# A change to a kernel

A Trainium2 kernel in raw Bass. Each change is traced through the code before it is run; then its result is given, and at the end why.

## The inputs

The reference program's inputs, by name, type and shape:

~~~text
x: float32 [32, 128, 512]
cond_1024: float32 [32, 512]
L0_cond_Wx: float32 [512, 2048]
L0_cond_Wh: float32 [512, 2048]
L0_cond_b: float32 [2048]
L1_cond_W_z: float32 [512, 512]
L1_cond_U_z: float32 [512, 512]
L1_cond_C_z: float32 [512, 512]
L1_cond_b_z: float32 [512]
L1_cond_W_r: float32 [512, 512]
L1_cond_U_r: float32 [512, 512]
L1_cond_C_r: float32 [512, 512]
L1_cond_b_r: float32 [512]
L1_cond_W: float32 [512, 512]
L1_cond_U: float32 [512, 512]
L1_cond_C: float32 [512, 512]
L1_cond_b: float32 [512]
~~~

## The kernel

This version passes the check below. Parts that the changes do not touch are left out, as marked.

~~~python
import concourse.bass as bass
from concourse import mybir
from contextlib import ExitStack
def lstm_then_gru(nc, x, cond, wx, wh, b0, w_z, u_z, c_z, b_z, w_r, u_r, c_r, b_r, w_h, u_h, c_h, b_h, out):
    f32 = mybir.dt.float32
    f16 = mybir.dt.float16
    bf16 = mybir.dt.bfloat16
    i32 = mybir.dt.int32
    ALU = mybir.AluOpType
    ACT = mybir.ActivationFunctionType
    AX = mybir.AxisListType
    B, T, D = x.shape
    P = 128
    K = D // P
    J = P // B
    GL, GG = 4, 3
    U = 8
    LAG = 1
    FL, F = 4, 8
    Q = 4
    NG = T // Q
    HI, LO = 0, 1
    PASSES = [(HI, HI), (HI, LO), (LO, HI)]
    FW = 36
    NL = 4
    SLAB = 2048
    assert T % U == 0 and J == K == 4 and U == 2 * Q and F == 2 * Q and FL == Q == NL and FW % Q == 0
    EXPONENT = 0x7F800000
    TOP = 14
    DOWN = 32
    LEAST = 2.0 ** (-2 * (16 + DOWN))
    HALF_BITS = float((129 + 2 * DOWN) << 22)
    def inverse_bits(n):
        return float((2 * 127 + n) << 23)
    def natural(a, t, count=Q):
        return a[:, t:t + count, :].rearrange("b t (k j p) -> j b (t k) p", k=K, j=J)
    with ExitStack() as ctx:
        def sbuf(name, shape, dt=f32):
            return ctx.enter_context(nc.sbuf_tensor(name, shape, dt))
        def psum(name, shape, dt=f32):
            return ctx.enter_context(nc.psum_tensor(name, shape, dt))
        def sem(name):
            return ctx.enter_context(nc.semaphore(name))
        wx2 = sbuf("wx2", [P, 2, K, GL * D], f16)
        wh2 = sbuf("wh2", [P, 2, K, GL * D], f16)
        w12 = sbuf("w12", [P, 2, K, GG, D], f16)
        u12 = sbuf("u12", [P, 2, K, GG, D], f16)
        stage = sbuf("stage", [P, 6, SLAB])
        sums = sbuf("sums", [P, 2 * K + 2 * GG])
        raw = sbuf("raw", [P, 2], bf16)
        ones16 = sbuf("ones16", [P, B], bf16)
        ones = sbuf("ones", [P, P])
        names = ["a_wx", "a_wh", "a_w", "a_u", "dummy", "larger", "inv_larger"]
        cols = sbuf("cols", [P, len(names)])
        col = {name: cols[:, n:n + 1] for n, name in enumerate(names)}
        powers = sbuf("powers", [P, 4])
        factors = sbuf("factors", [P, 4])
        undo = sbuf("undo", [P, 2])
        base = sbuf("base", [P, 2, 3])
        sc = sbuf("sc", [P, 2, 6])
        def a_x(r): return sc[:, r, 0:1]
        def a_h(r): return sc[:, r, 1:2]
        def r_l(r): return sc[:, r, 2:3]
        def a_y(r): return sc[:, r, 3:4]
        def a_g(r): return sc[:, r, 4:5]
        def r_g(r): return sc[:, r, 5:6]
        term0 = sbuf("term0", [P, GL, P])
        term1 = sbuf("term1", [P, GG * P])
        x_nat = sbuf("x_nat", [P, 2, Q * P])
        xT = sbuf("xT", [P, 2, Q * P])
        x2T = sbuf("x2T", [P, 2, 2, Q * P], f16)
        gates = sbuf("gates", [P, GL * P])
        ifo = gates[:, 0:3 * P]
        tg_cell = sbuf("tg_cell", [P, 2 * P])
        cell = tg_cell[:, P:2 * P]
        ig_fc = sbuf("ig_fc", [P, 2 * P])
        tanh_c = sbuf("tanh_c", [P, P])
        h_nat = sbuf("h_nat", [P, P])
        hT = sbuf("hT", [P, 2, P])
        h2T = sbuf("h2T", [P, 2, P], f16)
        h0T = sbuf("h0T", [P, P])
        yT = sbuf("yT", [P, Q, P])
        y_scaled = sbuf("y_scaled", [P, 2, P])
        y2T = sbuf("y2T", [P, Q, 2, P], f16)
        zr = sbuf("zr", [P, 2 * P])
        rg = sbuf("rg", [P, P])
        rgT = sbuf("rgT", [P, P])
        rg2T = sbuf("rg2T", [P, 2, P], f16)
        keep = sbuf("keep", [P, P])
        cand = sbuf("cand", [P, P])
        zc = sbuf("zc", [P, P])
        g_nat = sbuf("g_nat", [P, P])
# ... lines 93 to 96 left out
        oT, o_nat = o_area[:, 0].rearrange("p r (q c) -> p r q c", q=Q), o_area[:, 1]
        ps_l = [psum(f"ps_l{n}", [P, GL * P]) for n in range(NL)]
        ps_g = [psum(f"ps_g{n}", [P, GL * P]) for n in range(2)]
        ps_c = psum("ps_c", [P, GL * P])
        ps_fifth = ps_c
        ps_squares = ps_c[:, GG * P:GG * P + 2 * K + 2 * GG]
        ps_bound = psum("ps_bound", [P, GL * P])
        h0_in = sem("h0_in")
        x_in = [sem(f"x_in{n}") for n in range(2)]
        wx_in = [sem(f"wx_in{k}") for k in range(K)]
        wh_in = [sem(f"wh_in{k}") for k in range(K)]
        w1_in = [sem(f"w1_in{g}") for g in range(GG)]
        u1_in = [sem(f"u1_in{g}") for g in range(GG)]
        c1_in = [sem(f"c1_in{g}") for g in range(GG)]
        bias0_in = sem("bias0_in")
        bias1_in = sem("bias1_in")
        out_done = [sem(f"out_done{n}") for n in range(2)]
        zeroed = sem("zeroed")
        table_up = sem("table_up")
        wx_squares, wh_squares, w1_squares, u1_squares = (sem(f"{n}_squares") for n in ("wx", "wh", "w1", "u1"))
        squares_ps = sem("squares_ps")
        link_done = sem("link_done")
        wx_scale, wh_scale, w1_scale, u1_scale = (sem(f"{n}_scale") for n in ("wx", "wh", "w1", "u1"))
        wx_hi, wh_hi, w1_hi, u1_hi = (sem(f"{n}_hi") for n in ("wx", "wh", "w1", "u1"))
        wx_split, wh_split, w1_split, u1_split = (sem(f"{n}_split") for n in ("wx", "wh", "w1", "u1"))
        h0T_done = sem("h0T_done")
        cond_ps = sem("cond_ps")
        again_in = sem("again_in")
# ... lines 125 to 137 left out
        xT_done = sem("xT_done")
# ... lines 139 to 175 left out
        T_WH, T_W_SQUARES, T_U_SQUARES, T_WU_SCALE = 1, 2, 3, 4
        HALVES = 2
        assert LAG == 1 and T_WU_SCALE + 5 == F + LAG
        def ticks(tick):
            for t in range(T + LAG):
                tick(t, t % U, t // U)
        def runs_lstm(t):
            return t < T
        def runs_gru(t):
            return t >= LAG
        def rows(j):
            return slice(B * j, B * j + B)
        def place(area, n):
            flat = area[:].rearrange("p a k n -> p (a k n)") if area is wh2 else area[:].rearrange("p a k g n -> p (a k g n)")
            return flat[:, 2 * SLAB * n:2 * SLAB * (n + 1)].bitcast(f32)
        def by_gate(value):
            return value.rearrange("p (k n) -> p k n", k=K)
        wx_raw = [place(wh2, k) for k in range(K)]
        wh_raw = [place(w12, 0), place(w12, 1), place(w12, 2), place(u12, 0)]
        w_raw = [stage[:, g, :] for g in range(GG)]
        u_raw = [stage[:, GG + g, :] for g in range(GG)]
        c_raw = [place(u12, 1), place(u12, 2), o_area[:].rearrange("p a r n -> p (a r n)")]
        l_squared = x2T[:].rearrange("p r a n -> p (r a n)")
        g_squared = o_nat.rearrange("p r n -> p (r n)").bitcast(f16)
        N2 = SLAB // 2
        wx_again = [stage[:, k, :] for k in range(K)]
        b11, b12 = stage[:, 0:2, 0:N2], stage[:, 0:2, N2:]
        b21, b22 = stage[:, 2:4, 0:N2], stage[:, 2:4, N2:]
        t1, t3, t4, t2 = b11, b12, b21, b22
        N_T1, N_T3, N_T2, N_T4 = range(4)
        def parts(slab):
            return stage[:, slab, :].bitcast(f16).rearrange("p (a k n) -> p a k n", a=2, k=2)
        t_parts = [parts(4), parts(5), parts(0), parts(1)]
        t_whole = [t1, t3, t2, t4]
        pre = stage[:, 2, :].rearrange("p (t n) -> p t n", t=NL)
        xs = stage[:, 3, 0:Q * P]
        xs2 = stage[:, 3, Q * P:3 * Q * P].bitcast(f16).rearrange("p (r a n) -> p r a n", r=2, a=2)
        def blocks(x_group):
            v = x_group.rearrange("p (m s h c) -> p m s h c", m=2, s=2, h=2)
            return [v[:, :, a, b, :] for a in range(2) for b in range(2)]
        def in_pairs(n):
            return xs[:, P * n:P * n + P].rearrange("p (m c) -> p m c", m=2)
        T_AGAIN, T_MADE = 9, 12
        QUARTERS = 4
        T_HIGH = {T_MADE + 1 + p + (p >= 2 * QUARTERS): p for p in range(4 * QUARTERS)}
        T_LOW = {t + 1: p for t, p in T_HIGH.items()}
        NG_W = FW // Q
        assert max(T_LOW) <= FW - 5
        def quarter(area, p):
            return area[:, p % QUARTERS // 2, N2 // 2 * (p % 2):N2 // 2 * (p % 2 + 1)]
        @block.sync
        def _(sp):
            def load(t, r):
                for j in range(J):
                    sp.dma_start(x_nat[rows(j), r, :].rearrange("b (n p) -> b n p", p=B), natural(x, t)[j]
                                 ).then_inc(x_in[r], 16)
            def load_gate(to, w, done):
                sp.dma_start(by_gate(to), w.rearrange("(k p) n -> p k n", p=P)).then_inc(done, 16)
            for j in range(J // 2):
                sp.dma_start(x_nat[rows(j), 0, :].rearrange("b (n p) -> b n p", p=B), natural(x, 0)[j]).then_inc(x_in[0], 16)
            for k in range(K):
                sp.dma_start(wx_raw[k], wx[P * k:P * k + P, :]).then_inc(wx_in[k], 16)
            for k in range(K):
                sp.dma_start(wh_raw[k], wh[P * k:P * k + P, :]).then_inc(wh_in[k], 16)
            load(Q, 1)
            for g, w in enumerate((w_z, w_r, w_h)):
                load_gate(w_raw[g], w, w1_in[g])
            for g, w in enumerate((c_z, c_r, c_h)):
                load_gate(c_raw[g], w, c1_in[g])
            for g, w in enumerate((u_z, u_r, u_h)):
                load_gate(u_raw[g], w, u1_in[g])
            def store(t, r, group):
                sp.wait_ge(o_done, group + 1)
                for j in range(J):
                    sp.dma_start(natural(out, t)[j], o_nat[rows(j), r, :].rearrange("b (n p) -> b n p", p=B)
                                 ).then_inc(out_done[r], 16)
            def tick(t, n, i):
                q, r = n % Q, n // Q
                group = 2 * i + r
                if q == 0 and (group + 2 < NG):
                    sp.wait_ge(xT_done, group + 1)
                    load(t + 2 * Q, r)
                if t == T_AGAIN:
                    sp.wait_ge(cand_ps, F - 1)
                    sp.wait_ge(w1_split, HALVES * GG)
                    sp.wait_ge(u1_split, HALVES * GG)
                    for k in range(K):
                        sp.dma_start(wx_again[k], wx[P * k:P * k + P, :]).then_inc(again_in, 16)
                if q == Q - 1 and group >= 1:
                    store(Q * (group - 1), 1 - r, group - 1)
            ticks(tick)
            r = (NG - 1) % 2
            for t, count, done in ((T - Q, Q - 1, NG), (T - 1, 1, NG + 1)):
                sp.wait_ge(o_done, done)
                c = P * (t % Q)
                for j in range(J):
                    sp.dma_start(natural(out, t, count)[j], o_nat[rows(j), r, c:c + P * count].rearrange("b (n p) -> b n p", p=B)
                                 ).then_inc(out_done[r], 16)
            for r in range(2):
                sp.wait_ge(out_done[r], 16 * J * (NG // 2 + 1 + r))
        @block.gpsimd
        def _(pool):
            for j in range(J):
                pool.dma_start(h_nat[rows(j), :].rearrange("b (k p) -> b k p", k=K), cond.rearrange("b (k j p) -> j b k p", k=K, j=J)[j]
                               ).then_inc(h0_in, 16)
            for j in range(J):
                pool.dma_start(term0[rows(j), :, :].rearrange("b g (k p) -> b (g k) p", k=K),
                               b0.rearrange("(o n j p) -> j o n p", o=1, n=GL * K, j=J)[j].to_broadcast([B, GL * K, B])
                               ).then_inc(bias0_in, 16)
            for g, b in enumerate((b_z, b_r, b_h)):
                for j in range(J):
                    pool.dma_start(term1[rows(j), P * g:P * g + P].rearrange("b (k p) -> b k p", k=K),
                                   b.rearrange("(o k j p) -> j o k p", o=1, k=K, j=J)[j].to_broadcast([B, K, B])
                                   ).then_inc(bias1_in, 16)
            for r in range(2):
                pool.sem_inc(out_done[r], 16 * J)
            def add_out(s, m, group):
                pool.wait_ge(gT_done, s + 1)
                r, q = m // Q, m % Q
                if q == 0 and (s >= 2 * Q):
                    pool.wait_ge(o_done, group - 1)
                nc.gpsimd.tensor_tensor(oT[:, r, q, :], yT[:, q, :], gT[:, m % 2, :], ALU.add).then_inc(oT_done, 1)
            def make_t(p):
                to, of, less = ((t1, b12, b11), (t3, b22, b12), (t2, b22, t1), (t4, b21, t2))[p // QUARTERS]
                if p >= QUARTERS:
                    pool.wait_ge(t_made, p - QUARTERS + 1)
                nc.gpsimd.tensor_tensor(quarter(to, p), quarter(of, p), quarter(less, p), ALU.subtract).then_inc(t_made, 1)
            def make_s(r, group):
                a11, a12, a21, a22 = blocks(xT[:, r, :])
                s1, s2, s3, s4 = (in_pairs(m) for m in range(4))
                before = 4 * (group - NG_W)
                pool.wait_ge(xT_done, group + 1)
                if group > NG_W:
                    pool.wait_ge(xs_lo, group - NG_W)
                else:
                    pool.wait_ge(t_split, 4 * QUARTERS)
                nc.gpsimd.tensor_tensor(s1, a21, a22, ALU.add).then_inc(xs_done, 1)
                nc.gpsimd.tensor_tensor(s3, a11, a21, ALU.subtract).then_inc(xs_done, 1)
                pool.wait_ge(xs_done, before + 1)
                nc.gpsimd.tensor_tensor(s2, s1, a11, ALU.subtract).then_inc(xs_done, 1)
                pool.wait_ge(xs_done, before + 3)
                nc.gpsimd.tensor_tensor(s4, a12, s2, ALU.subtract).then_inc(xs_done, 1)
            def tick(t, n, i):
                q, r = n % Q, n // Q
                group = 2 * i + r
                if T_MADE <= t < T_MADE + 4 * QUARTERS:
                    if t == T_MADE:
                        pool.wait_ge(again_in, 16 * K)
                    pool.wait_ge(g_lo, t - F)
                    make_t(t - T_MADE)
                if t > LAG:
                    m = (n - LAG - 1) % U
                    add_out(t - LAG - 1, m, (t - LAG - 1) // Q)
                if runs_lstm(t):
                    pool.wait_ge(hT_done, t + 1)
                    if q == 0:
                        pool.wait_ge(xT_done, group + 1)
                    if Q <= t < F + Q:
                        pool.wait_ge(zr_ps, t - Q + 1)
                        pool.wait_ge(oT_done, t - Q + 1)
                    nc.gpsimd.tensor_tensor(yT[:, q, :], xT[:, r, P * q:P * q + P], hT[:, n % 2, :], ALU.add
                                            ).then_inc(yT_done, 1)
                if F <= t < T:
                    pool.wait_ge(yT_done, t + 1)
                    pool.wait_ge(scg_done, group + 1)
                    nc.gpsimd.tensor_scalar(y_scaled[:, n % 2, :], yT[:, q, :], a_y(r), None, ALU.mult
                                            ).then_inc(y_scaled_done, 1)
                    pool.wait_ge(y_hi, t + 1 - F)
                    nc.gpsimd.tensor_tensor(y2T[:, q, LO, :], y_scaled[:, n % 2, :], y2T[:, q, HI, :], ALU.subtract
                                            ).then_inc(y_lo, 1)
                if q == Q - 1 and NG_W <= group + 2 < NG:
                    make_s(r, group + 2)
                if t == T - 1:
                    pool.wait_ge(h_done, T)
                    nc.gpsimd.tensor_tensor(y_nat[:], x_nat[:, r, P * q:P * q + P], h_nat[:], ALU.add).then_inc(y_nat_done, 1)
            ticks(tick)
        @block.scalar
        def _(act):
            for j in range(J // 2, J):
                act.dma_start(x_nat[rows(j), 0, :].rearrange("b (n p) -> b n p", p=B), natural(x, 0)[j]).then_inc(x_in[0], 16)
            act.wait_ge(zeroed, 1)
            nc.scalar.activation(col["dummy"], col["dummy"], ACT.Sigmoid).then_inc(table_up, 1)
            def total(squared, value, n, done):
                nc.scalar.activation(squared, value, ACT.Square, scale=2.0 ** -DOWN, accum_out=sums[:, n:n + 1]).then_inc(done, 1)
            def hi_part(w2, value, scale, done):
                nc.scalar.mul(w2, value, scale).then_inc(done, 1)
            def wx_squared(k):
                act.wait_ge(wx_in[k], 16)
                if k > 0:
                    act.wait_ge(wx_squares, k)
                total(l_squared, wx_raw[k], k, wx_squares)
            def wh_squared(k):
                act.wait_ge(wh_in[k], 16)
                if k == 0:
                    act.wait_ge(wx_squares, K)
                else:
                    act.wait_ge(wh_squares, k)
                total(l_squared, wh_raw[k], K + k, wh_squares)
            def wx_high(k):
                hi_part(wx2[:, HI, k, :], wx_raw[k], col["a_wx"], wx_hi)
            def wh_high(k):
                hi_part(wh2[:, HI, k, :], wh_raw[k], col["a_wh"], wh_hi)
            def w_squared(g):
                act.wait_ge(w1_in[g], 16)
                if g == 0:
                    act.wait_ge(cond_ps, 1)
                else:
                    act.wait_ge(w1_squares, g)
                total(g_squared, w_raw[g], 2 * K + g, w1_squares)
            def u_squared(g):
                act.wait_ge(u1_in[g], 16)
                if g == 0:
                    act.wait_ge(w1_squares, GG)
                else:
                    act.wait_ge(u1_squares, g)
                total(g_squared, u_raw[g], 2 * K + GG + g, u1_squares)
            def w_high(g):
                hi_part(w12[:, HI, :, g, :], by_gate(w_raw[g]), col["a_w"], w1_hi)
            def u_high(g):
                hi_part(u12[:, HI, :, g, :], by_gate(u_raw[g]), col["a_u"], u1_hi)
            def t_high(p):
                n = p // QUARTERS
                act.wait_ge(t_made, p + 1)
                if n == N_T2:
                    act.wait_ge(t_split, QUARTERS + QUARTERS // 2)
                    act.wait_ge(t_made, 2 * QUARTERS + QUARTERS // 2)
                if n == N_T4:
                    act.wait_ge(t_split, 2 * QUARTERS)
                hi_part(quarter(t_parts[n][:, HI], p), quarter(t_whole[n], p), col["a_wx"], t_hi)
# ... lines 405 to 450 left out
            def tick(t, n, i):
# ... lines 452 to 477 left out
                if (q == 1 and 0 < group < NG_W - 1) or t == 2:
                    act.wait_ge(xT_done, group + 2)
                    act.wait_ge(scl_done, group + 2)
                    if t >= 2 * Q:
                        act.wait_ge(gates_ps, t - 1)
                    nc.scalar.mul(x2T[:, 1 - r, HI, :], xT[:, 1 - r, :], a_x(1 - r)).then_inc(x_hi, 1)
                if t != T_WH:
                    after_state(t)
# ... lines 486 to 495 left out
                if q == 0 and NG_W <= group + 1 < NG:
                    act.wait_ge(xT_done, group + 2)
                    act.wait_ge(scl_done, group + 2)
                    nc.scalar.mul(x2T[:, 1 - r, HI, :], xT[:, 1 - r, :], a_x(1 - r)).then_inc(x_hi, 1)
                    act.wait_ge(xs_done, 4 * (group + 2 - NG_W))
                    nc.scalar.mul(xs2[:, 1 - r, HI, :], xs, a_x(1 - r)).then_inc(xs_hi, 1)
            ticks(tick)
        @block.vector
        def _(dve):
            nc.vector.memset(col["dummy"], 0.0).then_inc(zeroed, 1)
            nc.vector.memset(ones[:], 1.0).then_inc(zeroed, 1)
            nc.vector.memset(ones16[:], 1.0).then_inc(zeroed, 1)
            nc.vector.memset(cell, 0.0).then_inc(cell_done, 1)
# ... lines 509 to 512 left out
            def link(instruction):
                links[0] += 1
                instruction.then_inc(link_done, 1)
                dve.wait_ge(link_done, links[0])
            def inverse(to, of, n):
                return nc.vector.tensor_scalar(to.bitcast(i32), of.bitcast(i32), -1.0, inverse_bits(n), ALU.mult, ALU.add)
            def power(to, of):
                return nc.vector.tensor_scalar(to.bitcast(i32), of.bitcast(i32), EXPONENT, None, ALU.bitwise_and)
            def weight_scale(n, first, count, name, done):
                dve.wait_ge(squares_ps, min(n + 1, 3))
                to = powers[:, n:n + 1]
                link(nc.vector.tensor_reduce(to, ps_squares[:, first:first + count], AX.X, ALU.add))
                link(nc.vector.tensor_scalar(to, to, LEAST, None, ALU.max))
                link(power(to, to))
                link(nc.vector.tensor_scalar(to.bitcast(i32), to.bitcast(i32), 0.5, HALF_BITS, ALU.mult, ALU.add))
                link(power(to, to))
                inverse(col[name], to, TOP).then_inc(done, 1)
                dve.wait_ge(done, 1)
            def common(n, w):
                link(nc.vector.tensor_tensor(col["larger"], powers[:, n:n + 1], powers[:, n + 1:n + 2], ALU.max))
                link(inverse(col["inv_larger"], col["larger"], 0))
                nc.vector.tensor_scalar(undo[:, w:w + 1], col["larger"], 2.0 ** (-2 * TOP), None, ALU.mult)
                link(nc.vector.tensor_scalar(factors[:, n:n + 2], powers[:, n:n + 2], col["inv_larger"], None, ALU.mult))
            def hi_part(hi, value, scale):
                return nc.vector.tensor_scalar(hi, value, scale, None, ALU.mult)
            def lo_part(lo, value, scale, hi):
                return nc.vector.scalar_tensor_tensor(lo, value, scale, hi, ALU.mult, ALU.subtract)
            def undone(to, ps, scale, term):
                return nc.vector.scalar_tensor_tensor(to, ps, scale, term, ALU.mult, ALU.add)
            def lstm_scales(r, group):
                dve.wait_ge(bound_ps, group)
                t0, t1, a = (base[:, r, c:c + 1] for c in range(3))
                if group < NG_W:
                    nc.vector.tensor_scalar(t0, ps_bound[:, r:r + 1], 1.0, None, ALU.add).then_inc(base_done, 1)
                else:
                    nc.vector.tensor_scalar(t0, ps_bound[:, r:r + 1], 1.0, 4.0, ALU.add, ALU.mult).then_inc(base_done, 1)
                dve.wait_ge(base_done, 3 * group - 2)
                power(t1, t0).then_inc(base_done, 1)
                dve.wait_ge(base_done, 3 * group - 1)
                inverse(a, t1, TOP).then_inc(base_done, 1)
                dve.wait_ge(base_done, 3 * group)
                nc.vector.tensor_scalar(sc[:, r, 0:2], factors[:, 0:2], a, None, ALU.mult)
                nc.vector.tensor_scalar(sc[:, r, 2:3], undo[:, 0:1], t1, None, ALU.mult).then_inc(scl_done, 1)
            def gru_scales(r, group):
                nc.vector.tensor_scalar(sc[:, r, 3:5], factors[:, 2:4], base[:, r, 2:3], None, ALU.mult)
                nc.vector.tensor_scalar(r_g(r), undo[:, 1:2], base[:, r, 1:2], None, ALU.mult).then_inc(scg_done, 1)
            def largest(r):
                nc.vector.tensor_reduce(raw[:, r:r + 1], x_nat[:, r, :], AX.X, ALU.max, apply_absolute_value=True
                                        ).then_inc(raw_x, 1)
            def turn(r):
                nc.vector.transpose(xT[:, r, :], x_nat[:, r, :]).then_inc(xT_done, 1)
            dve.wait_ge(x_in[0], 16 * J)
            turn(0)
            dve.wait_ge(h0_in, 16 * J)
            nc.vector.transpose(h0T[:], h_nat[:]).then_inc(h0T_done, 1)
            def wx_low(k):
                lo_part(wx2[:, LO, k, :], wx_raw[k], col["a_wx"], wx2[:, HI, k, :]).then_inc(wx_split, 1)
            def wh_low(k, half):
                dve.wait_ge(wh_hi, k + 1)
                c = slice(SLAB // HALVES * half, SLAB // HALVES * (half + 1))
                lo_part(wh2[:, LO, k, c], wh_raw[k][:, c], col["a_wh"], wh2[:, HI, k, c]).then_inc(wh_split, 1)
            def w_low(g, half):
                dve.wait_ge(w1_hi, g + 1)
                k = slice(K // HALVES * half, K // HALVES * (half + 1))
                lo_part(w12[:, LO, k, g, :], by_gate(w_raw[g])[:, k], col["a_w"], w12[:, HI, k, g, :]).then_inc(w1_split, 1)
            def u_low(g, half):
                dve.wait_ge(u1_hi, g + 1)
                k = slice(K // HALVES * half, K // HALVES * (half + 1))
                lo_part(u12[:, LO, k, g, :], by_gate(u_raw[g])[:, k], col["a_u"], u12[:, HI, k, g, :]).then_inc(u1_split, 1)
            def t_low(p):
                n = p // QUARTERS
                dve.wait_ge(t_hi, p + 1)
                lo_part(quarter(t_parts[n][:, LO], p), quarter(t_whole[n], p), col["a_wx"], quarter(t_parts[n][:, HI], p)
                        ).then_inc(t_split, 1)
            weight_scale(0, 0, K, "a_wx", wx_scale)
            link(hi_part(wx2[:, HI, 0, :], wx_raw[0], col["a_wx"]))
            wx_low(0)
            dve.wait_ge(wx_hi, 1)
            wx_low(1)
            dve.wait_ge(bias0_in, 16 * J)
            def after_sums(t):
                if t == T_WH:
                    weight_scale(1, K, K, "a_wh", wh_scale)
            def after_state(t):
                if t == 0:
                    dve.wait_ge(wx_hi, 2)
                    wx_low(2)
                    dve.wait_ge(x_in[1], 16 * J)
                    largest(1)
                if t == T_WH:
                    common(0, 0)
                    turn(1)
                    lstm_scales(1, 1)
                    dve.wait_ge(wx_hi, 3)
                    wx_low(3)
                    wh_low(0, 0)
                    wh_low(0, 1)
                    wh_low(1, 0)
                    dve.wait_ge(bias1_in, 16 * GG * J)
                    dve.wait_ge(cond_ps, 1)
                    link(nc.vector.tensor_tensor(term1[:], ps_c[:, 0:GG * P], term1[:], ALU.add))
            def after_cell(t):
                if t == T_WU_SCALE + 2:
                    w_low(1, 1)
                if t == T_WU_SCALE + 3:
                    u_low(0, 0)
                if t == T_WU_SCALE + 4:
                    u_low(1, 1)
                    u_low(2, 0)
                if t in T_LOW:
                    t_low(T_LOW[t])
# ... lines 624 to 654 left out
            def bias0(half):
                return term0[:].rearrange("p g c -> p (g c)")[:, half]
            def evict(n, u, to, ps, term):
                dve.wait_ge(seven_ps, 2 * (u - FW) + n)
                undone(to, ps, r_l(u // Q % 2), term).then_inc(evicted, 1)
            def first_out(u):
                evict(1, u, pre[:, u % NL, H1], ps_l[(u + 1) % NL][:, H2], bias0(H1))
            def fifth_out(u):
                evict(2, u, pre[:, (u + 1) % NL, H2], ps_fifth[:, H1], bias0(H2))
            def sixth_out(u):
                dve.wait_ge(evicted, 2 * (u - FW) + 2)
                evict(3, u, pre[:, u % NL, H2], ps_l[(u + 1) % NL][:, H2], pre[:, (u + 1) % NL, H2])
            def seventh_out(u):
                evict(4, u, pre[:, (u + 1) % NL, H1], ps_l[(u + 1) % NL][:, H2], bias0(H1))
            def new_state(t, n):
                dve.wait_ge(tanh_c_done, t + 1)
                nc.vector.tensor_tensor(h_nat[:], gates[:, 2 * P:3 * P], tanh_c[:], ALU.mult).then_inc(h_done, 1)
                dve.wait_ge(h_done, t + 1)
                if t >= 2:
                    dve.wait_ge(yT_done, t - 1)
                nc.vector.transpose(hT[:, n % 2, :], h_nat[:]).then_inc(hT_done, 1)
            def turn_out(r, group, count=Q):
                dve.wait_ge(oT_done, Q * group + count)
                nc.vector.transpose(o_nat[:, r, 0:P * count], oT[:, r, 0:count].rearrange("p t c -> p (t c)")).then_inc(o_done, 1)
            def tick(t, n, i):
# ... lines 680 to 686 left out
                if lstm:
# ... lines 688 to 690 left out
                    if t >= FW:
                        dve.wait_ge(evicted, 2 * (t - FW) + 3 if t % 2 == 0 else 2 * (t - FW) + 2)
                    to_add = pre[:, t % NL, :] if t >= FW else term0[:].rearrange("p g c -> p (g c)")
                    undone(gates[:, 3 * P:4 * P], ps_l[t % NL][:, 3 * P:4 * P], r_l(r), to_add[:, 3 * P:4 * P]).then_inc(tg_sum, 1)
                    undone(ifo, ps_l[t % NL][:, 0:3 * P], r_l(r), to_add[:, 0:3 * P]).then_inc(ifo_sum, 1)
                if q == 0 and NG_W <= group + 1 < NG:
                    lstm_scales(1 - r, group + 1)
                if q == 1 and NG_W <= group + 1 < NG:
                    dve.wait_ge(x_hi, group + 1)
                    lo_part(x2T[:, 1 - r, LO, :], xT[:, 1 - r, :], a_x(1 - r), x2T[:, 1 - r, HI, :]).then_inc(x_lo, 1)
                if q == 2 and NG_W <= group + 2 < NG:
                    dve.wait_ge(x_in[r], 16 * J * (i + 2))
                    largest(r)
                if q == 3 and group >= 1 and t < T:
                    dve.wait_ge(out_done[1 - r], 16 * J * ((group - 1) // 2 + 1))
                    turn_out(1 - r, group - 1)
                after_sums(t)
                if lstm:
                    dve.wait_ge(ifo_done, t + 1)
                    dve.wait_ge(cell_done, t + 1)
                    nc.vector.tensor_tensor(ig_fc[:], gates[:, 0:2 * P], tg_cell[:], ALU.mult).then_inc(ig_fc_done, 1)
# ... lines 712 to 720 left out
                if gru:
                    if m % Q == 0:
                        dve.wait_ge(scg_done, (group if m // Q == r else group - 1) + 1)
                    dve.wait_ge(zr_ps, s + 1)
                    undone(zr[:], ps_g[s % 2][:, 0:2 * P], r_g(r_s), term1[:, 0:2 * P]).then_inc(zr_sum, 1)
                if lstm and t != T_WH:
                    new_state(t, n)
# ... lines 728 to 757 left out
                if q == 3 and NG_W <= group + 2 < NG:
                    dve.wait_ge(yT_done, t + 1)
                    turn(r)
                if q == 1 and NG_W <= group + 1 < NG:
                    dve.wait_ge(xs_hi, group + 2 - NG_W)
                    lo_part(xs2[:, 1 - r, LO, :], xs, a_x(1 - r), xs2[:, 1 - r, HI, :]).then_inc(xs_lo, 1)
                if q == 2 and (group + 1 < NG):
                    if group + 1 < NG_W:
                        dve.wait_ge(x_hi, group + 1)
                        lo_part(x2T[:, 1 - r, LO, :], xT[:, 1 - r, :], a_x(1 - r), x2T[:, 1 - r, HI, :]).then_inc(x_lo, 1)
                    if group + 1 >= F // Q:
                        dve.wait_ge(cand_sum, t - 2)
                        gru_scales(1 - r, group + 1)
                if q == 3 and group + 2 < NG_W:
                    dve.wait_ge(x_in[r], 16 * J * (i + 2))
                    largest(r)
                if gru:
                    if s > 0:
                        dve.wait_ge(cand_ps, s)
                    undone(cand[:], ps_g[s % 2][:, 2 * P:3 * P], r_g(r_s), term1[:, 2 * P:3 * P]).then_inc(cand_sum, 1)
                    after_cand(t)
                    if FW <= t + 2 < T and q % 2 == 0:
                        first_out(t + 2)
                    if FW <= t + 1 < T and q % 2 == 1:
# ... lines 782 to 803 left out
        def _(pe):
            by_pass = [(a, b, k) for a, b in PASSES for k in range(K)]
            def product(bank, c0, c1, moving, still, first, last, opens, closes, steps=by_pass):
                for a, b, k in steps[first:last]:
                    for j in range(J):
                        mm = nc.tensor.matmul(bank[B * j:B * j + B, c0:c1].rearrange("p (n c) -> p n c", c=B),
                                              still(a, k), moving(b, k, j),
                                              start=opens and (a, b, k) == steps[0],
                                              stop=closes and (a, b, k) == steps[-1], skip_group_check=True)
                return mm
            def as_given(bank, c0, still, weights, chunk, opens, closes):
                for j in range(J):
                    mm = nc.tensor.matmul(bank[rows(j), c0:c0 + weights.shape[1] // J].rearrange("p (n c) -> p n c", c=B),
                                          still[:, B * chunk:B * chunk + B],
                                          weights.rearrange("p (n j c) -> p j n c", j=J, c=B)[:, j],
                                          start=opens, stop=closes, skip_group_check=True)
                return mm
            def wx_of(b, k, j):
                return wx2[:, b, k, :].rearrange("p (n j c) -> p j n c", j=J, c=B)[:, j]
            def wh_of(b, k, j):
                return wh2[:, b, k, :].rearrange("p (n j c) -> p j n c", j=J, c=B)[:, j]
            def w_of(b, k, j):
                return w12[:, b, k, :, :].rearrange("p g (n j c) -> p j (g n) c", j=J, c=B)[:, j]
            def u_of(g0, g1):
                return lambda b, k, j: u12[:, b, k, g0:g1, :].rearrange("p g (n j c) -> p j (g n) c", j=J, c=B)[:, j]
            def x_of(r, q):
                return lambda a, k: x2T[:, r, a, P * q + B * k:P * q + B * k + B]
            def y_of(q):
                return lambda a, k: y2T[:, q, a, B * k:B * k + B]
            def state_of(s2T):
                return lambda a, k: s2T[:, a, B * k:B * k + B]
            HALF, WAIT = 6, 8
            END = len(by_pass)
            def bound(r, group):
                pe.wait_ge(raw_x, group)
                for j in range(J):
                    mm = nc.tensor.matmul(ps_bound[rows(j), r:r + 1], ones16[:], raw[:, r:r + 1], start=True, stop=True)
                mm.then_inc(bound_ps, 1)
            def squares(first, count):
                nc.tensor.matmul(ps_squares[:, first:first + count], ones[:], sums[:, first:first + count],
                                 start=True, stop=True).then_inc(squares_ps, 1)
            def gate_as_given(bank, g, still, raw_weights, chunks, opens, closes):
                for k in chunks:
                    mm = as_given(bank, P * g, still, by_gate(raw_weights)[:, k, :], k, opens and (g, k) == (0, 0), closes and k == K - 1)
                return mm
            FOURTH = 3
            halves = [(a, b, k) for a, b in PASSES for k in range(K // 2)]
            def seventh(bank, half, operand, weights, opens, first=0, last=len(halves)):
                for a, b, k in halves[first:last]:
                    for j in range(J):
                        mm = nc.tensor.matmul(bank[rows(j), 2 * P * half:2 * P * half + 2 * P].rearrange("p (n c) -> p n c", c=B),
                                              operand(a, k),
                                              weights(b, k).rearrange("p (n j c) -> p j n c", j=J, c=B)[:, j],
                                              start=opens and (a, b, k) == halves[0], stop=(a, b, k) == halves[-1],
                                              skip_group_check=True)
                return mm
            def a_of(r, q, half):
                return lambda a, k: x2T[:, r, a, P * q + B * (2 * half + k):P * q + B * (2 * half + k) + B]
            def s_of(r, n, m):
                c = P * (n - 1) + P // 2 * m
                return lambda a, k: xs2[:, r, a, c + B * k:c + B * k + B]
            def b_of(half, columns):
                return lambda b, k: wx2[:, b, 2 * half + k, N2 * columns:N2 * columns + N2]
            def t_of(n):
                return lambda b, k: t_parts[n][:, b, k, :]
            pe.wait_ge(zeroed, 3)
            pe.wait_ge(xT_done, 1)
            for k in range(K):
                pe.wait_ge(wx_in[k], 16)
                for t in range(FL - 1):
                    as_given(ps_l[t], 0, xT[:, 0, P * t:P * t + P], wx_raw[k], k, k == 0, False)
            pe.wait_ge(wx_squares, K)
            squares(0, K)
            def go_on(count):
                product(ps_l[0], 0, GL * P, wx_of, x_of((NG - 1) % 2, Q - 1), 0, count, True, False)
            def tick(t, n, i):
                s, q, r = t - LAG, n % Q, n // Q
                group = 2 * i + r
                lstm, gru = runs_lstm(t), runs_gru(t)
                if lstm and t < FL:
                    pe.wait_ge(hT_done if t > 0 else h0T_done, max(t, 1))
                    state = hT[:, (t - 1) % 2, :] if t > 0 else h0T[:]
                    for k in range(K):
                        if t == 0:
# ... lines 888 to 890 left out
                    if t == 0:
                        for k in range(K):
                            as_given(ps_l[FL - 1], 0, xT[:, 0, P * (FL - 1):P * FL], wx_raw[k], k, k == 0, False)
                elif lstm:
                    if t == FL:
                        pe.wait_ge(wh_split, HALVES * K)
                    if t >= FW and q % 2 == 1:
                        pe.wait_ge(evicted, 2 * (t - FW) + 2)
                    pe.wait_ge(h_hi, t + 1 - FL)
                    product(ps_l[t % NL], 0, GL * P, wh_of, state_of(h2T), 0, WAIT, False, False)
                    pe.wait_ge(h_lo, t + 1 - FL)
                    product(ps_l[t % NL], 0, GL * P, wh_of, state_of(h2T), WAIT, END, False, True).then_inc(gates_ps, 1)
                if t == T_WH:
                    pe.wait_ge(wh_squares, K)
                    squares(K, K)
                    bound(1, 1)
                m = t - 1
                if 0 <= m < T and m >= 2:
                    pe.wait_ge(cand_sum, m - 1)
                if 0 <= m < F:
                    pe.wait_ge(yT_done, m + 1)
                    for g in range(GG):
                        if m == 0:
                            pe.wait_ge(w1_in[g], 16)
                        gate_as_given(ps_g[m % 2], g, yT[:, m % Q, :], w_raw[g], (0, 1), True, False)
                elif F <= m < T:
                    if m == F:
                        pe.wait_ge(w1_split, HALVES * GG)
                    pe.wait_ge(y_hi, m + 1 - F)
                    product(ps_g[m % 2], 0, GG * P, w_of, y_of(m % Q), 0, HALF, True, False)
                if 0 <= m < F:
                    for g in range(GG):
# ... lines 923 to 944 left out
                elif recurs:
                    if s == F:
                        pe.wait_ge(u1_split, HALVES * (GG - 1))
                    pe.wait_ge(g_hi, s - F + 1)
                    product(ps_g[s % 2], 0, 2 * P, u_of(0, 2), state_of(g2T), 0, WAIT, False, False)
                    pe.wait_ge(g_lo, s - F + 1)
                    product(ps_g[s % 2], 0, 2 * P, u_of(0, 2), state_of(g2T), WAIT, END, False, True).then_inc(zr_ps, 1)
                if FL - 1 <= t < FW - 1:
                    if t == FL - 1:
# ... lines 954 to 958 left out
                if t == T_WU_SCALE:
                    pe.wait_ge(w1_squares, GG)
                    pe.wait_ge(u1_squares, GG)
                    squares(2 * K, 2 * GG)
                if q % 2 == 0:
# ... lines 964 to 966 left out
                    if FW <= t + 2 < T:
# ... lines 968 to 973 left out
                        if u > FW:
                            pe.wait_ge(evicted, 2 * (u - FW) - 2)
                        seventh(ps_fifth, 0, s_of(ru, 1, qu // 2), t_of(N_T1), True).then_inc(seven_ps, 1)
                elif FW <= t + 1 < T:
                    u, v = t + 1, t + 2
# ... lines 979 to 1000 left out
                if recurs and s < F:
                    pe.wait_ge(rgT_done, s)
                    if s == 1:
                        pe.wait_ge(u1_in[2], 16)
                    gate_as_given(ps_g[s % 2], 2, rgT, u_raw[2], range(K), False, True).then_inc(cand_ps, 1)
                elif recurs:
                    if s == F:
                        pe.wait_ge(u1_split, HALVES * GG)
                    pe.wait_ge(rg_hi, s - F + 1)
                    product(ps_g[s % 2], 2 * P, 3 * P, u_of(2, 3), state_of(rg2T), 0, WAIT, False, False)
# ... lines 1011 to 1014 left out
_INS = ['x', 'cond_1024', 'L0_cond_Wx', 'L0_cond_Wh', 'L0_cond_b',
# ... lines 1016 to 1018 left out
def kernel(**inputs):
# ... lines 1020 to 1025 left out
    for name in _INS:
        a = _np.ascontiguousarray(inputs[name])
        arrays[f"in_{name}_dram"] = a
        args.append(nc.dram_tensor(f"in_{name}_dram", a.shape, _mybir.dt.from_np(a.dtype), kind="ExternalInput").ap())
    shape = inputs['x'].shape
    out = nc.dram_tensor("out_0_dram", shape, _mybir.dt.float32, kind="ExternalOutput").ap()
# ... lines 1032 to 1035 left out
~~~

## The check

Each version is built for the chip and then run in the instruction-level simulator with its race detector on. The run must end, and the outputs must be finite and agree with the reference within bounds. A version can fail by a data race, a semaphore race, a deadlock, NaN or inf, wrong values, a read of memory that it has not written, or a refusal by the build. The simulator fills memory that was never written with NaN and refuses most reads of bytes that still belong to an earlier tile. The race detector takes semaphore waits and drains, with what follows from them, as order. Queue order serves between TensorE's matmuls and transposes, except in the row-tile case below; on another engine it does not order a compute instruction's write after an earlier compute instruction's read, whatever the distance. It also counts as data races, when nothing orders them, two engines on one PSUM bank and 32-partition quadrant, reads included; two matmuls from different row tiles of one tiling mode into one bank and quadrant; and two Pool instructions in which different Q7 cores both read or both write the same 16 partitions, the cores being counted from each operand's start partition. A wait on an engine's compute instruction covers its earlier compute instructions. Most reads of SBUF or PSUM bytes last written under another tensor's name are refused, padding included.

## Change 1, to the kernel above

~~~diff
--- before.py
+++ after.py
@@ -50,6 +50,7 @@
         raw = sbuf("raw", [P, 2], bf16)
         ones16 = sbuf("ones16", [P, B], bf16)
         ones = sbuf("ones", [P, P])
+        unit = sbuf("unit", [P, P])
         names = ["a_wx", "a_wh", "a_w", "a_u", "dummy", "larger", "inv_larger"]
         cols = sbuf("cols", [P, len(names)])
         col = {name: cols[:, n:n + 1] for n, name in enumerate(names)}
@@ -80,6 +81,7 @@
         h2T = sbuf("h2T", [P, 2, P], f16)
         h0T = sbuf("h0T", [P, P])
         yT = sbuf("yT", [P, Q, P])
+        h0_rows = yT[0:B].rearrange("b q c -> b (q c)")
         y_scaled = sbuf("y_scaled", [P, 2, P])
         y2T = sbuf("y2T", [P, Q, 2, P], f16)
         zr = sbuf("zr", [P, 2 * P])
@@ -110,6 +112,10 @@
         c1_in = [sem(f"c1_in{g}") for g in range(GG)]
         bias0_in = sem("bias0_in")
         bias1_in = sem("bias1_in")
+        unit_made = sem("unit_made")
+        rows_ps = sem("rows_ps")
+        spread_ps = sem("spread_ps")
+        term_done = sem("term_done")
         out_done = [sem(f"out_done{n}") for n in range(2)]
         zeroed = sem("zeroed")
         table_up = sem("table_up")
@@ -195,6 +201,7 @@
         w_raw = [stage[:, g, :] for g in range(GG)]
         u_raw = [stage[:, GG + g, :] for g in range(GG)]
         c_raw = [place(u12, 1), place(u12, 2), o_area[:].rearrange("p a r n -> p (a r n)")]
+        biases = stage[0:1, GG + 2, :]
         l_squared = x2T[:].rearrange("p r a n -> p (r a n)")
         g_squared = o_nat.rearrange("p r n -> p (r n)").bitcast(f16)
         N2 = SLAB // 2
@@ -231,17 +238,16 @@
                                  ).then_inc(x_in[r], 16)
             def load_gate(to, w, done):
                 sp.dma_start(by_gate(to), w.rearrange("(k p) n -> p k n", p=P)).then_inc(done, 16)
-            for j in range(J // 2):
-                sp.dma_start(x_nat[rows(j), 0, :].rearrange("b (n p) -> b n p", p=B), natural(x, 0)[j]).then_inc(x_in[0], 16)
+            sp.dma_start(x_nat[:, 0, :], x[:, 0:Q, :]).then_inc(x_in[0], 16)
             for k in range(K):
                 sp.dma_start(wx_raw[k], wx[P * k:P * k + P, :]).then_inc(wx_in[k], 16)
             for k in range(K):
                 sp.dma_start(wh_raw[k], wh[P * k:P * k + P, :]).then_inc(wh_in[k], 16)
-            load(Q, 1)
             for g, w in enumerate((w_z, w_r, w_h)):
                 load_gate(w_raw[g], w, w1_in[g])
             for g, w in enumerate((c_z, c_r, c_h)):
                 load_gate(c_raw[g], w, c1_in[g])
+            sp.wait_ge(spread_ps, 2)
             for g, w in enumerate((u_z, u_r, u_h)):
                 load_gate(u_raw[g], w, u1_in[g])
             def store(t, r, group):
@@ -275,18 +281,14 @@
                 sp.wait_ge(out_done[r], 16 * J * (NG // 2 + 1 + r))
         @block.gpsimd
         def _(pool):
-            for j in range(J):
-                pool.dma_start(h_nat[rows(j), :].rearrange("b (k p) -> b k p", k=K), cond.rearrange("b (k j p) -> j b k p", k=K, j=J)[j]
-                               ).then_inc(h0_in, 16)
-            for j in range(J):
-                pool.dma_start(term0[rows(j), :, :].rearrange("b g (k p) -> b (g k) p", k=K),
-                               b0.rearrange("(o n j p) -> j o n p", o=1, n=GL * K, j=J)[j].to_broadcast([B, GL * K, B])
-                               ).then_inc(bias0_in, 16)
+            nc.gpsimd.memset(unit[:], 1.0).then_inc(unit_made, 1)
+            pool.wait_ge(unit_made, 1)
+            nc.gpsimd.affine_select(unit[:], unit[:], pattern=[[1, P]], compare_op=ALU.is_equal, fill=0.0, base=0,
+                                    channel_multiplier=-1).then_inc(unit_made, 1)
+            pool.dma_start(biases, b0.rearrange("(o n) -> o n", o=1)).then_inc(bias0_in, 16)
+            pool.wait_ge(spread_ps, 1)
             for g, b in enumerate((b_z, b_r, b_h)):
-                for j in range(J):
-                    pool.dma_start(term1[rows(j), P * g:P * g + P].rearrange("b (k p) -> b k p", k=K),
-                                   b.rearrange("(o k j p) -> j o k p", o=1, k=K, j=J)[j].to_broadcast([B, K, B])
-                                   ).then_inc(bias1_in, 16)
+                pool.dma_start(biases[:, D * g:D * g + D], b.rearrange("(o n) -> o n", o=1)).then_inc(bias1_in, 16)
             for r in range(2):
                 pool.sem_inc(out_done[r], 16 * J)
             def add_out(s, m, group):
@@ -351,8 +353,8 @@
             ticks(tick)
         @block.scalar
         def _(act):
-            for j in range(J // 2, J):
-                act.dma_start(x_nat[rows(j), 0, :].rearrange("b (n p) -> b n p", p=B), natural(x, 0)[j]).then_inc(x_in[0], 16)
+            act.dma_start(h0_rows, cond).then_inc(h0_in, 16)
+            act.dma_start(x_nat[:, 1, :], x[:, Q:2 * Q, :]).then_inc(x_in[1], 16)
             act.wait_ge(zeroed, 1)
             nc.scalar.activation(col["dummy"], col["dummy"], ACT.Sigmoid).then_inc(table_up, 1)
             def total(squared, value, n, done):
@@ -561,10 +563,18 @@
                                         ).then_inc(raw_x, 1)
             def turn(r):
                 nc.vector.transpose(xT[:, r, :], x_nat[:, r, :]).then_inc(xT_done, 1)
-            dve.wait_ge(x_in[0], 16 * J)
-            turn(0)
-            dve.wait_ge(h0_in, 16 * J)
-            nc.vector.transpose(h0T[:], h_nat[:]).then_inc(h0T_done, 1)
+            def rows_turned(r):
+                dve.wait_ge(rows_ps, 1 + 2 * r)
+                nc.vector.tensor_copy(xT[:, r, :].rearrange("p (t k b) -> p t k b", t=Q, k=K),
+                                      ps_g[r][:].rearrange("p (k b t) -> p t k b", k=K, t=Q)).then_inc(xT_done, 1)
+            rows_turned(0)
+            dve.wait_ge(rows_ps, 2)
+            nc.vector.tensor_copy(h0T[:], ps_c[:, 0:P]).then_inc(h0T_done, 1)
+            dve.wait_ge(x_in[1], 16)
+            largest(1)
+            rows_turned(1)
+            dve.wait_ge(spread_ps, 1)
+            nc.vector.tensor_copy(term0[:].rearrange("p g c -> p (g c)"), ps_bound[:]).then_inc(term_done, 1)
             def wx_low(k):
                 lo_part(wx2[:, LO, k, :], wx_raw[k], col["a_wx"], wx2[:, HI, k, :]).then_inc(wx_split, 1)
             def wh_low(k, half):
@@ -589,7 +599,9 @@
             wx_low(0)
             dve.wait_ge(wx_hi, 1)
             wx_low(1)
-            dve.wait_ge(bias0_in, 16 * J)
+            dve.wait_ge(spread_ps, 2)
+            nc.vector.tensor_copy(term1[:], ps_g[0][:, 0:GG * P]).then_inc(term_done, 1)
+            dve.wait_ge(term_done, 2)
             def after_sums(t):
                 if t == T_WH:
                     weight_scale(1, K, K, "a_wh", wh_scale)
@@ -597,18 +609,14 @@
                 if t == 0:
                     dve.wait_ge(wx_hi, 2)
                     wx_low(2)
-                    dve.wait_ge(x_in[1], 16 * J)
-                    largest(1)
                 if t == T_WH:
                     common(0, 0)
-                    turn(1)
                     lstm_scales(1, 1)
                     dve.wait_ge(wx_hi, 3)
                     wx_low(3)
                     wh_low(0, 0)
                     wh_low(0, 1)
                     wh_low(1, 0)
-                    dve.wait_ge(bias1_in, 16 * GG * J)
                     dve.wait_ge(cond_ps, 1)
                     link(nc.vector.tensor_tensor(term1[:], ps_c[:, 0:GG * P], term1[:], ALU.add))
             def after_cell(t):
@@ -699,7 +707,7 @@
                     dve.wait_ge(x_hi, group + 1)
                     lo_part(x2T[:, 1 - r, LO, :], xT[:, 1 - r, :], a_x(1 - r), x2T[:, 1 - r, HI, :]).then_inc(x_lo, 1)
                 if q == 2 and NG_W <= group + 2 < NG:
-                    dve.wait_ge(x_in[r], 16 * J * (i + 2))
+                    dve.wait_ge(x_in[r], 16 + 16 * J * (i + 1))
                     largest(r)
                 if q == 3 and group >= 1 and t < T:
                     dve.wait_ge(out_done[1 - r], 16 * J * ((group - 1) // 2 + 1))
@@ -769,7 +777,7 @@
                         dve.wait_ge(cand_sum, t - 2)
                         gru_scales(1 - r, group + 1)
                 if q == 3 and group + 2 < NG_W:
-                    dve.wait_ge(x_in[r], 16 * J * (i + 2))
+                    dve.wait_ge(x_in[r], 16 + 16 * J * (i + 1))
                     largest(r)
                 if gru:
                     if s > 0:
@@ -866,10 +874,35 @@
                 return lambda b, k: wx2[:, b, 2 * half + k, N2 * columns:N2 * columns + N2]
             def t_of(n):
                 return lambda b, k: t_parts[n][:, b, k, :]
+            def turn_rows(r):
+                for k in range(K):
+                    mm = nc.tensor.transpose(ps_g[r][:, P * k:P * k + P], x_nat[:, r, P * k:P * k + P], unit[:])
+                mm.then_inc(rows_ps, 1)
+            def spread(bank, columns):
+                for j in range(J):
+                    mm = nc.tensor.matmul(bank[rows(j), 0:columns].rearrange("p (n c) -> p n c", c=B), ones[0:1, 0:B],
+                                          biases[:, 0:J * columns].rearrange("p (n j c) -> p j n c", j=J, c=B)[:, j],
+                                          start=True, stop=True)
+                mm.then_inc(spread_ps, 1)
             pe.wait_ge(zeroed, 3)
+            pe.wait_ge(unit_made, 2)
+            pe.wait_ge(x_in[0], 16)
+            turn_rows(0)
+            pe.wait_ge(h0_in, 16)
+            for k in range(K):
+                mm = nc.tensor.transpose(ps_c[:, B * k:B * k + B], h0_rows[:, P * k:P * k + P], unit[0:B, 0:B])
+            mm.then_inc(rows_ps, 1)
+            pe.wait_ge(x_in[1], 16)
+            turn_rows(1)
             pe.wait_ge(xT_done, 1)
             for k in range(K):
                 pe.wait_ge(wx_in[k], 16)
+                if k == 1:
+                    pe.wait_ge(bias0_in, 16)
+                    spread(ps_bound, GL * P)
+                if k == K - 1:
+                    pe.wait_ge(bias1_in, 16 * GG)
+                    spread(ps_g[0], GG * P)
                 for t in range(FL - 1):
                     as_given(ps_l[t], 0, xT[:, 0, P * t:P * t + P], wx_raw[k], k, k == 0, False)
             pe.wait_ge(wx_squares, K)
@@ -903,6 +936,7 @@
                 if t == T_WH:
                     pe.wait_ge(wh_squares, K)
                     squares(K, K)
+                    pe.wait_ge(term_done, 2)
                     bound(1, 1)
                 m = t - 1
                 if 0 <= m < T and m >= 2:
~~~

### Trace

1. The hunks, in order.
- New SBUF tensor `unit` [128,128] fp32.
- `h0_rows`: view of `yT`, partitions 0..31, 512 columns.
- New semaphores `unit_made`, `rows_ps`, `spread_ps`, `term_done`.
- `biases`: partition 0 of `stage` slab 5, the slab of `u_raw[2]`.
- SP: group 0 becomes one DMA `x_nat[:, 0, :] <- x[:, 0:Q, :]`; `load(Q, 1)` removed; wait `spread_ps >= 2` before the `u_raw` loads.
- Pool: builds `unit`; loads `b0`, then after `spread_ps >= 1` the three GRU biases, into `biases`; the load of `h_nat` is removed.
- ACT: loads `cond` into `h0_rows` and group 1 into `x_nat[:, 1, :]`.
- DVE prologue: copies `ps_g[0]`, `ps_c`, `ps_g[1]`, `ps_bound` into `xT`, `h0T`, `term0`; `largest(1)` moves here.
- DVE: copies `ps_g[0]` into `term1`, waits `term_done >= 2`.
- `after_state` loses `largest(1)`, `turn(1)` and two waits.
- Two `x_in` waits are recounted.
- PE: transposes into `ps_g[r]`, `ps_c`; `spread` into `ps_bound`, `ps_g[0]`; wait `term_done >= 2` before `bound(1, 1)`.

2. Layouts. J = 4 gives B = 32; K = 4 gives D = 512.
The old `turn` left `xT[32j+p, 128t+32k+b] = x[b,t,128k+32j+p]`. The new DMA puts row (b,t) on partition 4b+t. The transpose of chunk k gives `ps_g[r][d, 128k+4b+t]`, read as `(k b t)` and written as `(t k b)`: the same `xT`.
`h0T[d, 32k+b] = cond[b,128k+d]` matches likewise.
`spread` gives partition 32j+b, column (n,c) = `b0[128n+32j+c]`, n = 0..15, as before. For `term1`, 1536 values give n = 4g+k, also as before.
`largest(1)` reduces all 128 partitions and `bound` contracts over all of them; the sum of maxima still bounds the group.
The source `x[:, 0:4, :]` is [32,4,512] and the destination [128,512], equal in count. Whether the builder pairs these shapes is not printed, and the Trainium skill does not say.

3. Operands. GpSimd touches only SBUF `unit`. The fp32 transposes write fp32 PSUM within one bank. Each DVE copy has one PSUM input. `spread` starts both operands at partition 0 and writes at partitions 0, 32, 64, 96, one quadrant each, with `start=True`. The memset and `affine_select` are joined by `pool.wait_ge(unit_made, 1)`, and PE waits for 2.

4. Row tiles. `spread` contracts over 1 partition, the `h0_rows` transposes over 32, the rest over 128. Could different row tiles of one mode share a bank? All start at partition 0, so all are row tile 0, and PE queue order serves.

5. `x_in` counts. Group 0 and group 1 now add 16 each. At t = 0 SP waits `xT_done >= 1` and adds 64 to `x_in[0]`: total 80. DVE at t = 3 (i = 0) waits 16 + 64 = 80. At t = 7, `x_in[1]` is 16 + 64 = 80. At i = 3 the wait is 272 = 16 + 4·64; the last trip follows the same formula.
Can a later increment meet the new waits for 16? The t = 0 load follows `xT_done >= 1`, which follows `rows_ps >= 1`, which follows PE's wait on `x_in[0]`. The t = 4 load follows `xT_done >= 2`, from `rows_turned(1)`, after both waits on `x_in[1]`. Those chains also place the reloads after PE's reads of `x_nat` and after `largest(1)`.

6. `biases`. Pool overwrites columns 0..1535 after `spread_ps >= 1`, the end of PE's read of `b0`. PE reads again after `bias1_in >= 48`, three DMAs of 16. SP overwrites slab 5 after `spread_ps >= 2`. Every access is chained.

7. Deadlock? `spread_ps = 2` needs `wx_in[0..3]`, issued by SP before its wait, `bias1_in`, and `xT_done >= 1`. DVE's `weight_scale(0)` needs `squares_ps >= 1`, issued by PE after both spreads. Pool blocks on `spread_ps >= 1`, which needs its own earlier DMA. PE's `term_done >= 2` at t = 1 is met in DVE's prologue. No cycle forms.

8. `ps_g[0]`. PE transposes; DVE reads after `rows_ps >= 1`; the second `spread` follows `pe.wait_ge(xT_done, 1)`; DVE reads it after `spread_ps >= 2`. The next printed PE write is `gate_as_given(ps_g[0], ...)` at t = 1 (m = 0), after `pe.wait_ge(term_done, 2)` in the same tick. That wait covers the read. It also covers DVE's reads of `ps_g[1]` (next written at t = 2) and of `ps_bound` (next written by `bound(1, 1)`).

9. `ps_c`. PE writes columns 0..127 with the four transposes. DVE then runs
`dve.wait_ge(rows_ps, 2)`
`nc.vector.tensor_copy(h0T[:], ps_c[:, 0:P]).then_inc(h0T_done, 1)`.
In the passing version `h0T` came from SBUF `h_nat`, so DVE had no read of this bank this early. The next PE write into the bank is
`pe.wait_ge(wx_squares, K)`
`squares(0, K)`,
which writes `ps_squares[:, 0:4]` = `ps_c[:, 384:388]` on all 128 partitions. `ps_c` is 512 fp32, one bank. The Trainium skill, page "PSUM — Partial Sum Buffer", states that a TensorE write and a VectorE read on one bank and quadrant collide even on disjoint columns. What orders the `h0T` copy before `squares(0, K)`?
PE's waits up to there are `zeroed`, `unit_made`, `x_in[0]`, `h0_in`, `x_in[1]`, `xT_done >= 1`, `wx_in[k]`, `bias0_in`, `bias1_in`, `wx_squares`.
- `xT_done >= 1` is DVE's first copy, issued before the `h0T` copy; it covers earlier DVE work only.
- `bias1_in` follows Pool's wait on `spread_ps >= 1`, a PE count.
- `wx_squares` comes from ACT. `wx_squared` waits on `wx_in[k]` and `wx_squares`; the printed ACT prologue waits on `zeroed >= 1`. The calls to `wx_squared` are in the left-out lines 405 to 450.
- PE's wait on `h0T_done` stands in tick 0, after `squares(0, K)`.
All this code is printed without a gap on PE. No printed line puts the DVE read before the PE write, so two engines touch bank `ps_c` on all four quadrants unordered.

10. `h0_rows` in `yT`. Pool's first write of `yT[:, 0, :]` waits `hT_done >= 1`, a DVE instruction later than the `h0T` copy, which followed `rows_ps >= 2`. PE's read is finished by then. The product with `c_raw` that raises `cond_ps` is left out.

11. `h_nat` has lost its initial load. The printed readers (`new_state`, Pool at t = T−1) follow the write in `new_state`. `term0` and `term1` are read on DVE after `dve.wait_ge(term_done, 2)`. `xT[:, 1]` is read by ACT at t = 2 after `xT_done >= 2`. The `out_done` increments on Pool come later but well before the first DVE wait at t = 7 is satisfied by them. `unit` adds 512 bytes a partition; the total cannot be formed.

12. Weighing. Layouts, counts, `biases`, `ps_g` and `ps_bound` close on printed waits. One place does not: DVE's copy out of `ps_c[:, 0:P]` against PE's `squares(0, K)` in the same bank. In time the copy probably ends long before, but no semaphore chain states it, and that gap is the same on every schedule. A refusal of the unequal DMA shapes or for space would come earlier but is only possible. The forecast is a data race on bank `ps_c` in the prologue.

Verdict before the run: it fails with a data race (chance of passing: 17 in 100).

### Result

The version failed with a data race.

~~~text
PsumBankConflict: PSUM bank conflict (core 0): PE WRITE(ps_c) and the earlier DVE READ(ps_c) both use PSUM bank 6, partitions 0-31, and nothing orders them: the earlier instruction is DVE instruction #9 and engine PE is only synchronized with DVE instructions through #8.
Prior Instruction I-4280 : DVE TensorCopy wait:S[rows_ps]>=2 out=[dt.float32@h0T_set:[[128, 128], [1, 128]]] in=[dt.float32@ps_c_set:[[512, 128], [1, 128]]]  update:S[h0T_done]++1
Current Instruction I-10782 :  PE Matmult wait:S[wx_squares]>=4 out=[dt.float32@ps_c_set+384:[[512, 128], [1, 4]]] in=[dt.float32@sums_set:[[14, 128], [1, 4]], dt.float32@ones_set:[[128, 128], [1, 128]]] start_tensor_calc=True stop_tensor_calc=True tile_size=(128, 128) tile_position=(0, 0)  update:S[squares_ps]++1
~~~

## Trying a fix

Step 9 found it. The message's DVE TensorCopy is the `h0T` copy, its PE Matmult at `ps_c` offset 384 is `squares(0, K)`, and DVE #8, the last known to PE, is `rows_turned(0)`. A PE wait on `h0T_done` must precede that write.

~~~diff
--- before.py
+++ after.py
@@ -907,4 +907,5 @@
                     as_given(ps_l[t], 0, xT[:, 0, P * t:P * t + P], wx_raw[k], k, k == 0, False)
             pe.wait_ge(wx_squares, K)
+            pe.wait_ge(h0T_done, 1)
             squares(0, K)
             def go_on(count):
~~~

`h0T_done` is raised by the very copy that reads `ps_c`, so PE's write follows it in all four quadrants. The copy needs only `rows_ps >= 2`, which PE raises earlier, so no cycle forms. The printed accesses to `ps_g[0]`, `ps_g[1]` and `ps_bound` already have waits. What remains is a fault that the first stop hid: wrong values from the new DMA shapes, the first ticks in left-out lines, or a moved count. Chance of passing: 84 in 100.

The patched version passed the check.

The run confirms the cure in build and simulator; the patched version was not run on a chip. "A PE wait on `h0T_done` must precede that write" is too strong: `xT_done >= 2`, raised by the later `rows_turned(1)`, would also order it. No other printed place needs mending.

## Why change 1 failed

The Trainium skill, page "PSUM — Partial Sum Buffer", gives the rule: two engines on one bank and quadrant need an order, whatever the columns.

`squares(0, K)` also stands in the original kernel. There `h0T` was transposed from SBUF `h_nat`, so no printed DVE read of `ps_c` preceded it.

On a chip, that page reports `PSUM_COLLISION` and wrong reads only when the accesses overlap in time. Many matmuls and PE's waits for the bias DMAs stand on PE between its wait for `xT_done >= 1` and this write, so overlap looks unlikely; not run.

The trace in hindsight. Step 9 decided it, and it holds. It left open the calls to `wx_squared` in left-out lines; the message shows that they carry no order to the `h0T` copy. Step 10 left the `cond_ps` product unseen. The patched version's pass settles, for the build and simulator, the doubts of steps 2, 11 and 12 on the unequal DMA shapes and on space. Step 12's remark that the copy probably ends long before is a guess about time that no run tested.

To carry over. When a change stages data in a PSUM bank that already has other uses and adds a VectorE or ScalarE read of it, find the next TensorE write into any column of that bank and quadrant, and check that a chain of waits, direct or through another engine, orders the read before the write. A wait on a later compute instruction of the reading engine serves too.
